# A change to a kernel

A Trainium2 kernel in raw Bass. Each change is traced through the code before it is run; then its result is given, and at the end why.

## The inputs

From the reference program:

~~~python
kernel_name = 'mk_macaron_d1_jaxref_r8_a0e4fb'
~~~

The reference program's inputs, by name, type and shape:

~~~text
L0_attn_x: float32 [8, 512, 128]
L0_attn_wq: float32 [128, 128]
L0_attn_bq: float32 [128]
L0_attn_wk: float32 [128, 128]
L0_attn_bk: float32 [128]
L0_attn_wv: float32 [128, 128]
L0_attn_bv: float32 [128]
L0_attn_wo: float32 [128, 128]
L0_attn_bo: float32 [128]
L0_ffn_W_r: float32 [128, 128]
L0_ffn_W_k: float32 [128, 128]
L0_ffn_W_v: float32 [128, 128]
L0_ffn_mu_r: float32 [128]
L0_ffn_mu_k: float32 [128]
~~~

## The kernel

This version passes the check below. Lines that stand in the diff are not repeated here, as marked.

~~~python
import numpy as np
import concourse.bass as bass
from concourse import mybir
from contextlib import ExitStack
W_R, W_K, W_V, WQ, WK, WV, WO = range(7)
MU_R, MU_K, BQ, BV = range(4)
BK, BO = range(2)
HEADS = 16
LN_EPS = 1e-5
DEN_EPS = 1e-6
def macaron_block(nc: bass.Bass, x: bass.AP, weights: bass.AP, columns: bass.AP, rows: bass.AP, out: bass.AP):
    fp32 = mybir.dt.float32
    bf16 = mybir.dt.bfloat16
    ALU = mybir.AluOpType
    ACT = mybir.ActivationFunctionType
    B, S, D = x.shape
    P = 128
    T = S // P
    DH = D // HEADS
    assert D == P and S == 512
    UNITS = 3 * B
    MV = nc.vector.BN_AGGR_DIM
    def ffn(u):
        return 0 <= u < B or 2 * B <= u < UNITS
    def att(u):
        return B <= u < 2 * B
    def layers(u):
# ... lines 28 to 33 stand in the diff
    with ctx:
        def sb(name, shape, dt=fp32):
            return ctx.enter_context(nc.sbuf_tensor(name, shape, dt))
        def sem(name):
            return ctx.enter_context(nc.semaphore(name))
        X = sb("X", [P, B, T, D])
        W = sb("W", [P, 7, D])
        Wv4 = sb("Wv4", [P, D])
        COL = sb("COL", [P, 4])
        ROW = sb("ROW", [P, 2, D])
        prev_mu = sb("prev_mu", [P, 2])
        bv_heads = sb("bv_heads", [P, D])
        bv_wo = sb("bv_wo", [P, D])
        ident = sb("ident", [P, P])
        head_mask = sb("head_mask", [P, HEADS, DH])
        head_of = sb("head_of", [P, HEADS])
# ... lines 50 to 56 stand in the diff
        stats = ring("stats", 4, [P, T, nc.vector.BN_STATS_DIM])
        mean_var = ring("mean_var", 4, [P, T, MV])
        var_eps = ring("var_eps", 4, [P, T])
        rstd = ring("rstd", 4, [P, T])
        neg_mean = ring("neg_mean", 4, [P, T])
        shift = ring("shift", 4, [P, T])
        xn = ring("xn", 4, [P, T, D])
        xnT = ring("xnT", 3, [P, S])
        xkT = ring("xkT", 2, [P, S])
        xrT = ring("xrT", 2, [P, S])
        kpos = ring("kpos", 2, [P, S])
        kact = ring("kact", 2, [P, S])
        gate = ring("gate", 2, [P, T, D])
        gated = ring("gated", 2, [P, T, D])
        ek = ring("ek", 2, [P, T, D])
        rk = ring("rk", 2, [P, T, D])
        kf = ring("kf", 2, [P, T, D])
        eq = ring("eq", 2, [P, S])
        rq = ring("rq", 2, [P, S])
        qfT = ring("qfT", 2, [P, S])
        gram = ring("gram", 2, [P, D])
        kf2 = ring("kf2", 2, [P, T // 2, D])
        kf1 = ring("kf1", 2, [P, D])
        ksum = ring("ksum", 2, [P, 1])
        ksum_head = ring("ksum_head", 2, [P, HEADS])
        kvT = ring("kvT", 2, [P, D])
        kvo = ring("kvo", 2, [P, D])
        den = ring("den", 2, [P, T, HEADS])
        z = ring("z", 2, [P, T, HEADS])
        z_wide = ring("z_wide", 2, [P, T, HEADS, DH])
        qzT = ring("qzT", 2, [P, S])
        bank = [ctx.enter_context(nc.psum_tensor(f"bank{i}", [P, 512], fp32)) for i in range(8)]
        bank_T = bank[0:2]
        bank_K, bank_R, bank_V = bank[2:4], bank[4:6], bank[6:8]
# ... lines 91 to 97 stand in the diff
        bias_ready = sem("bias_ready")
        bias_step = sem("bias_step")
        setup_done = sem("setup_done")
        stats_done = sem("stats_done")
        mean_var_ready = sem("mean_var_ready")
        var_eps_done = sem("var_eps_done")
        rstd_ready = sem("rstd_ready")
        xn_ready = sem("xn_ready")
        t_ready = sem("t_ready")
        xnT_ready = sem("xnT_ready")
        mu_x_ready = sem("mu_x_ready")
        shift_ready = sem("shift_ready")
        xn_act_ready = sem("xn_act_ready")
        bo_added = sem("bo_added")
        kf2_done = sem("kf2_done")
        kf1_ready = sem("kf1_ready")
        bv_wo_ps_ready = sem("bv_wo_ps_ready")
        bv_wo_ready = sem("bv_wo_ready")
        xk_ready = sem("xk_ready")
        xr_ready = sem("xr_ready")
        k_ready = sem("k_ready")
        r_ready = sem("r_ready")
        kpos_done = sem("kpos_done")
        kact_ready = sem("kact_ready")
        gate_ready = sem("gate_ready")
        v_ready = sem("v_ready")
        gated_ready = sem("gated_ready")
        x_gated = sem("x_gated")
        ak_ready = sem("ak_ready")
        aq_ready = sem("aq_ready")
        ek_ready = sem("ek_ready")
        eq_ready = sem("eq_ready")
        kf_ready = sem("kf_ready")
        qf_ready = sem("qf_ready")
        gram_ps_ready = sem("gram_ps_ready")
        ksum_ps_ready = sem("ksum_ps_ready")
        gram_ready = sem("gram_ready")
        ksum_ready = sem("ksum_ready")
        kvT_ps_ready = sem("kvT_ps_ready")
        kvT_ready = sem("kvT_ready")
        den_ps_ready = sem("den_ps_ready")
        den_done = sem("den_done")
        z_ready = sem("z_ready")
        z_wide_ready = sem("z_wide_ready")
        zT_ready = sem("zT_ready")
        kvo_ps_ready = sem("kvo_ps_ready")
        kvo_ready = sem("kvo_ready")
        qz_ready = sem("qz_ready")
# ... lines 146 to 153 stand in the diff
        @block.sync
        def _(sp):
# ... lines 156 to 162 stand in the diff
        def _(pool):
            nc.gpsimd.memset(ident[:], 0.0).then_inc(pool_step, 1)
            nc.gpsimd.memset(minus_half[:], -0.5).then_inc(pool_step, 1)
# ... lines 166 to 171 stand in the diff
                if u >= 4:
                    pool.wait_ge(xn_act_ready, u - 3)
                nc.gpsimd.tensor_scalar(var_eps[r][:], mean_var[r][:, :, 1], 1.0, LN_EPS, ALU.mult,
                                        ALU.add).then_inc(var_eps_done, 1)
                nc.gpsimd.tensor_scalar(neg_mean[r][:], mean_var[r][:, :, 0], -1.0, 0.0, ALU.mult, ALU.add)
                pool.wait_ge(var_eps_done, u + 1)
# ... lines 178 to 188 stand in the diff
                pool.wait_ge(kf_ready, n)
                if n > 2:
                    pool.wait_ge(ksum_ps_ready, n - 2)
                nc.gpsimd.tensor_tensor(kf2[u % 2][:], k[:, 0:T // 2, :], k[:, T // 2:T, :], ALU.add).then_inc(kf2_done, 1)
# ... lines 193 to 201 stand in the diff
                pool.wait_ge(pool_step, 4)
                for lo in range(2):
                    base, sign = ((0, 1), (DH - 1, -1))[lo]
                    nc.gpsimd.affine_select(out=head_mask[:], in_=head_mask[:], compare_op=ALU.is_ge, fill=0.0,
                                            base=base, pattern=[[-sign * DH, HEADS], [0, DH]],
                                            channel_multiplier=sign).then_inc(masks_made, 1)
                    nc.gpsimd.affine_select(out=head_of[:], in_=head_of[:], compare_op=ALU.is_ge, fill=0.0,
                                            base=base, pattern=[[-sign * DH, HEADS]],
# ... lines 210 to 242 stand in the diff
                    if atts(u) > 3:
# ... lines 244 to 267 stand in the diff
                if n > 2:
# ... lines 269 to 274 stand in the diff
                if n > 2:
                    act.wait_ge(kf_ready, n - 2)
# ... lines 277 to 282 stand in the diff
                if n > 2:
# ... lines 284 to 289 stand in the diff
                if n > 2:
                    act.wait_ge(zT_ready, n - 2)
# ... lines 292 to 323 stand in the diff
                    dve.wait_ge(x_loaded[c], 16)
                elif u < 2 * B:
                    dve.wait_ge(x_gated, c + 1)
                else:
                    dve.wait_ge(x_attended, c + 1)
                if u >= 4:
                    dve.wait_ge(shift_ready, u - 3)
# ... lines 331 to 340 stand in the diff
                if u >= 4:
                    dve.wait_ge(t_ready, u - 3)
                    if att(u - 4):
                        dve.wait_ge(gram_ps_ready, atts(u - 4))
                for t in range(T):
                    if t in act_tiles(u):
                        continue
# ... lines 348 to 353 stand in the diff
                prev = bank_T[u % 2][:, 0:S - 1]
                for mixed, m, ready in ((xkT, MU_K, xk_ready), (xrT, MU_R, xr_ready)):
# ... lines 356 to 361 stand in the diff
                dve.wait_ge(gate_ready, n)
                if n > 2:
                    dve.wait_ge(x_gated, n - 2)
# ... lines 365 to 370 stand in the diff
                if n > 2:
                    dve.wait_ge(gram_ps_ready, n - 2)
# ... lines 373 to 400 stand in the diff
                nc.vector.tensor_scalar(den[u % 2][:].rearrange("p t h -> p (t h)"), bank_d[:, 64:64 + T * HEADS],
# ... lines 402 to 472 stand in the diff
                if u >= 2:
                    if ffn(u - 2):
                        pe.wait_ge(xr_ready, layers(u - 2))
                    else:
                        pe.wait_ge(xnT_ready, atts(u - 2))
# ... lines 478 to 486 stand in the diff
                    pe.wait_ge(ek_ready, B)
# ... lines 488 to 493 stand in the diff
                if n > 2:
                    pe.wait_ge(gate_ready, n - 2)
                if u == 2 * B:
                    pe.wait_ge(eq_ready, B)
                if u == 2 * B + 1:
                    pe.wait_ge(qz_ready, B)
                for t in range(T):
# ... lines 501 to 506 stand in the diff
                if n > 2:
# ... lines 508 to 513 stand in the diff
                    pe.wait_ge(x_attended, B)
                for t in range(T):
# ... lines 516 to 521 stand in the diff
                if n == 1:
                    pe.wait_ge(bias_ready, 1)
# ... lines 524 to 534 stand in the diff
                    pe.wait_ge(gate_ready, B - 1)
# ... lines 536 to 541 stand in the diff
                if n == 1:
                    pe.wait_ge(kpos_done, B)
                if n > 1:
                    pe.wait_ge(kvo_ready, n - 1)
                for t in range(T):
# ... lines 547 to 552 stand in the diff
                if n == 1:
                    pe.wait_ge(gated_ready, B - 1)
# ... lines 555 to 564 stand in the diff
                pe.wait_ge(ksum_ready, n)
                for t in range(T):
# ... lines 567 to 572 stand in the diff
                if n == 1:
                    pe.wait_ge(gate_ready, B)
                if n > 1:
                    pe.wait_ge(qz_ready, n - 1)
                for t in range(T):
# ... lines 578 to 587 stand in the diff
                pe.wait_ge(qz_ready, n)
                if n == 1:
                    pe.wait_ge(gated_ready, B)
                if n > 1:
                    pe.wait_ge(x_attended, n - 1)
                for t in range(T):
# ... lines 594 to 627 stand in the diff
    given = {k: np.ascontiguousarray(v) for k, v in inputs.items()}
    arrays = {
        "x": given["L0_attn_x"],
        "weights": np.concatenate([given[f"L0_ffn_{n}"].T for n in ("W_r", "W_k", "W_v")]
                                  + [given[f"L0_attn_{n}"] for n in ("wq", "wk", "wv", "wo")], axis=0),
        "columns": np.stack([given["L0_ffn_mu_r"], given["L0_ffn_mu_k"], given["L0_attn_bq"], given["L0_attn_bv"]],
                            axis=1),
        "rows": np.stack([given["L0_attn_bk"], given["L0_attn_bo"]], axis=0),
    }
    arrays = {k: np.ascontiguousarray(v) for k, v in arrays.items()}
    nc = bacc.Bacc("TRN2", target_bir_lowering=False, num_devices=1)
    args = [nc.dram_tensor(k, v.shape, mybir.dt.from_np(v.dtype), kind="ExternalInput").ap() for k, v in arrays.items()]
    out = nc.dram_tensor("out", arrays["x"].shape, mybir.dt.float32, kind="ExternalOutput").ap()
    macaron_block(nc, *args, out)
    r = run(nc, [arrays], core_ids=[0])
    return r.results[0]["out"]
~~~

## The check

Each version is built for the chip and then run in the instruction-level simulator with its race detector on. The run must end, and the outputs must be finite and agree with the reference within bounds. A version can fail by a data race, a semaphore race, a deadlock, NaN or inf, wrong values, a read of memory that it has not written, or a refusal by the build. The simulator fills memory that was never written with NaN and refuses most reads of bytes that still belong to an earlier tile. The race detector takes semaphore waits and drains, with what follows from them, as order. Queue order serves between TensorE's matmuls and transposes, except in the row-tile case below; on another engine it does not order a compute instruction's write after an earlier compute instruction's read, whatever the distance. It also counts as data races, when nothing orders them, two engines on one PSUM bank and 32-partition quadrant, reads included; two matmuls from different row tiles of one tiling mode into one bank and quadrant; and two Pool instructions in which different Q7 cores both read or both write the same 16 partitions, the cores being counted from each operand's start partition. A wait on an engine's compute instruction covers its earlier compute instructions. Most reads of SBUF or PSUM bytes last written under another tensor's name are refused, padding included.

## Change 1, to the kernel above

~~~diff
--- before.py
+++ after.py
@@ -28,6 +28,10 @@
         return u + 1 if u < B else B if u < 2 * B else u + 1 - B
     def atts(u):
         return min(max(u + 1 - B, 0), B)
+    def of(kind):
+        return lambda stage: lambda u, *rest: stage(u, *rest) if kind(u) else None
+    def unit(u):
+        return 0 <= u < UNITS
     def act_tiles(u):
         return range(1, T) if att(u) else range(2, T)
     ctx = ExitStack()
@@ -50,7 +54,7 @@
         ones = sb("ones", [P, 1])
         minus_half = sb("minus_half", [P, T])
         third = sb("third", [P, P], bf16)
-        bias_k = sb("bias_k", [P, T, D], bf16)
+        bias_k = sb("bias_k", [P, D], bf16)
         part = [sb(f"part{n}", [P, D], bf16 if n < 2 else fp32) for n in range(4)]
         def ring(name, n, shape):
             return [sb(f"{name}{i}", shape) for i in range(n)]
@@ -91,7 +95,10 @@
         bank_k, bank_q, bank_d = bank[2], bank[4], bank[6]
         bank_g, bank_z, bank_o = bank[3], bank[5], bank[7]
         x_loaded = [sem(f"x_loaded{c}") for c in range(B)]
-        consts_loaded = sem("consts_loaded")
+        columns_loaded = sem("columns_loaded")
+        weights_loaded = sem("weights_loaded")
+        rows_loaded = sem("rows_loaded")
+        x_gated_last = sem("x_gated_last")
         id_made = sem("id_made")
         masks_made = sem("masks_made")
         pool_step = sem("pool_step")
@@ -146,8 +153,8 @@
         o_ready = sem("o_ready")
         x_attended = sem("x_attended")
         stored = sem("stored")
-        N_CONST = 3
-        STEPS = range(-4, UNITS + 1)
+        WARM = 50
+        BY_VECTOR = (UNITS - 1,)
         block = ctx.enter_context(nc.Block())
         def tiles(ap):
             return ap.rearrange("(t p) d -> p t d", p=P)
@@ -156,7 +163,10 @@
             for c in range(B):
                 sp.dma_start(X[:, c], tiles(x[c])).then_inc(x_loaded[c], 16)
             for c in range(B):
-                sp.wait_ge(x_gated, B + c + 1)
+                if 2 * B + c in BY_VECTOR:
+                    sp.wait_ge(x_gated_last, 1)
+                else:
+                    sp.wait_ge(x_gated, B + c + 1)
                 sp.dma_start(tiles(out[c]), X[:, c]).then_inc(stored, 16)
             sp.wait_ge(stored, 16 * B)
         @block.gpsimd
@@ -166,6 +176,7 @@
             pool.wait_ge(pool_step, 2)
             nc.gpsimd.affine_select(out=ident[:], in_=ident[:], compare_op=ALU.not_equal, fill=1.0, base=0,
                                     pattern=[[-1, P]], channel_multiplier=1).then_inc(id_made, 1)
+            @of(unit)
             def rstd_of(u):
                 r = u % 4
                 pool.wait_ge(mean_var_ready, u + 1)
@@ -178,11 +189,15 @@
                 nc.gpsimd.tensor_tensor(rstd[r][:], var_eps[r][:], minus_half[:], ALU.pow).then_inc(rstd_ready, 1)
                 pool.wait_ge(rstd_ready, u + 1)
                 nc.gpsimd.tensor_tensor(shift[r][:], neg_mean[r][:], rstd[r][:], ALU.mult).then_inc(shift_ready, 1)
+            @of(att)
             def add_bo(u):
+                if u == B:
+                    pool.wait_ge(rows_loaded, 16)
                 pool.wait_ge(xn_ready, u + 1)
                 pool.wait_ge(xn_act_ready, u + 1)
                 bo = ROW[:, BO, :].unsqueeze(1).to_broadcast([P, T, D])
                 nc.gpsimd.tensor_tensor(X[:, u % B], X[:, u % B], bo, ALU.add).then_inc(bo_added, 1)
+            @of(att)
             def sum_kf(u):
                 n = atts(u)
                 k = kf[u % 2]
@@ -193,9 +208,21 @@
                 pool.wait_ge(kf2_done, n)
                 nc.gpsimd.tensor_tensor(kf1[u % 2][:], kf2[u % 2][:, 0, :], kf2[u % 2][:, 1, :],
                                         ALU.add).then_inc(kf1_ready, 1)
+            @of(lambda u: ffn(u) and u not in BY_VECTOR)
             def add_gated(u):
                 pool.wait_ge(gated_ready, layers(u))
                 nc.gpsimd.tensor_tensor(X[:, u % B], X[:, u % B], gated[u % 2][:], ALU.add).then_inc(x_gated, 1)
+            def split_bk():
+                pool.wait_ge(rows_loaded, 16)
+                a, b, rest, rest2 = part
+                R = ROW[:, BK, :]
+                nc.gpsimd.tensor_copy(a[:], R).then_inc(bias_step, 1)
+                pool.wait_ge(bias_step, 1)
+                nc.gpsimd.tensor_tensor(rest[:], R, a[:], ALU.subtract).then_inc(bias_step, 1)
+                pool.wait_ge(bias_step, 2)
+                nc.gpsimd.tensor_copy(b[:], rest[:]).then_inc(bias_step, 1)
+                pool.wait_ge(bias_step, 3)
+                nc.gpsimd.tensor_tensor(rest2[:], rest[:], b[:], ALU.subtract).then_inc(bias_step, 1)
             def masks():
                 nc.gpsimd.memset(head_mask[:], 1.0).then_inc(pool_step, 1)
                 nc.gpsimd.memset(head_of[:], 1.0).then_inc(pool_step, 1)
@@ -210,33 +237,54 @@
                                             channel_multiplier=sign).then_inc(masks_made, 1)
                     pool.wait_ge(masks_made, 2 * lo + 2)
             masks()
-            for s in STEPS:
-                if att(s - 1):
-                    sum_kf(s - 1)
-                if ffn(s - 1):
-                    add_gated(s - 1)
-                if 0 <= s + 4 < UNITS:
-                    rstd_of(s + 4)
-                if s == 0:
-                    pool.wait_ge(consts_loaded, 16 * N_CONST)
-                if att(s + 2):
-                    add_bo(s + 2)
+            rstd_of(0)
+            rstd_of(1)
+            rstd_of(2)
+            rstd_of(3)
+            split_bk()
+            rstd_of(4)
+            rstd_of(5)
+            rstd_of(6)
+            for s in range(2, 8):
+                add_gated(s - 2)
+                rstd_of(s + 5)
+            for s in range(8, 16):
+                sum_kf(s - 1)
+                add_gated(s - 2)
+                rstd_of(s + 5)
+                add_bo(s - 1)
+            sum_kf(15)
+            rstd_of(21)
+            add_bo(15)
+            rstd_of(22)
+            for s in range(18, 22):
+                add_gated(s - 2)
+                rstd_of(s + 5)
+            add_gated(20)
+            add_gated(21)
+            add_gated(22)
         @block.scalar
         def _(act):
-            act.dma_start(COL[:], columns).then_inc(consts_loaded, 16)
-            act.dma_start(W[:], weights.rearrange("(i p) d -> p i d", p=P)).then_inc(consts_loaded, 16)
-            act.dma_start(ROW[:], rows.partition_broadcast(P)).then_inc(consts_loaded, 16)
-            def normalize(u):
-                r, c = u % 4, u % B
-                act.wait_ge(shift_ready, u + 1)
-                if u >= 4:
-                    act.wait_ge(t_ready, u - 3)
-                    if att(u - 4):
-                        act.wait_ge(gram_ps_ready, atts(u - 4))
-                for t in act_tiles(u):
-                    last = nc.scalar.activation(xn[r][:, t, :], X[:, c, t, :], ACT.Identity,
-                                                bias=shift[r][:, t:t + 1], scale=rstd[r][:, t:t + 1])
-                last.then_inc(xn_act_ready, 1)
+            act.dma_start(COL[:], columns).then_inc(columns_loaded, 16)
+            act.dma_start(W[:], weights.rearrange("(i p) d -> p i d", p=P)).then_inc(weights_loaded, 16)
+            act.dma_start(ROW[:], rows.partition_broadcast(P)).then_inc(rows_loaded, 16)
+            @of(unit)
+            def normalize(u, n):
+                r, c, mine = u % 4, u % B, act_tiles(u)
+                if n >= len(mine):
+                    return
+                if n == 0:
+                    act.wait_ge(shift_ready, u + 1)
+                    if u >= 4:
+                        act.wait_ge(t_ready, u - 3)
+                        if att(u - 4):
+                            act.wait_ge(gram_ps_ready, atts(u - 4))
+                t = mine[n]
+                done = nc.scalar.activation(xn[r][:, t, :], X[:, c, t, :], ACT.Identity,
+                                            bias=shift[r][:, t:t + 1], scale=rstd[r][:, t:t + 1])
+                if t == T - 1:
+                    done.then_inc(xn_act_ready, 1)
+            @of(unit)
             def take_xnT(u):
                 act.wait_ge(t_ready, u + 1)
                 if att(u):
@@ -244,24 +292,29 @@
                         act.wait_ge(aq_ready, atts(u) - 3)
                     nc.scalar.activation(xnT[u % 3][:], bank_T[u % 2][:], ACT.Copy).then_inc(xnT_ready, 1)
                 else:
+                    if u == 0:
+                        act.wait_ge(columns_loaded, 16)
                     if layers(u) > 2:
                         act.wait_ge(k_ready, layers(u) - 2)
                         act.wait_ge(r_ready, layers(u) - 2)
                     nc.scalar.activation(xkT[u % 2][:], bank_T[u % 2][:], ACT.Copy, scale=COL[:, MU_K:MU_K + 1])
                     nc.scalar.activation(xrT[u % 2][:], bank_T[u % 2][:], ACT.Copy,
                                          scale=COL[:, MU_R:MU_R + 1]).then_inc(mu_x_ready, 1)
+            @of(ffn)
             def relu_k(u):
                 n = layers(u)
                 act.wait_ge(k_ready, n)
                 if n > 2:
                     act.wait_ge(kact_ready, n - 2)
                 nc.scalar.activation(kpos[u % 2][:], bank_K[u % 2][:], ACT.Relu).then_inc(kpos_done, 1)
+            @of(ffn)
             def square_k(u):
                 n = layers(u)
                 act.wait_ge(kpos_done, n)
                 if n > 2:
                     act.wait_ge(v_ready, n - 2)
                 nc.scalar.activation(kact[u % 2][:], kpos[u % 2][:], ACT.Square).then_inc(kact_ready, 1)
+            @of(ffn)
             def gate_of(u):
                 n = layers(u)
                 act.wait_ge(r_ready, n)
@@ -269,6 +322,7 @@
                     act.wait_ge(gated_ready, n - 2)
                 nc.scalar.activation(gate[u % 2][:].rearrange("p t d -> p (t d)"), bank_R[u % 2][:], ACT.Tanh,
                                      scale=0.5).then_inc(gate_ready, 1)
+            @of(att)
             def features_k(u):
                 n = atts(u)
                 act.wait_ge(ak_ready, n)
@@ -277,6 +331,7 @@
                 flat = [r[u % 2][:].rearrange("p t d -> p (t d)") for r in (ek, rk)]
                 nc.scalar.activation(flat[0], bank_k[:], ACT.Exp)
                 nc.scalar.activation(flat[1], bank_k[:], ACT.Relu).then_inc(ek_ready, 1)
+            @of(att)
             def features_q(u):
                 n = atts(u)
                 act.wait_ge(aq_ready, n)
@@ -284,6 +339,7 @@
                     act.wait_ge(qf_ready, n - 2)
                 nc.scalar.activation(eq[u % 2][:], bank_q[:], ACT.Exp, bias=COL[:, BQ:BQ + 1])
                 nc.scalar.activation(rq[u % 2][:], bank_q[:], ACT.Relu, bias=COL[:, BQ:BQ + 1]).then_inc(eq_ready, 1)
+            @of(att)
             def widen_z(u):
                 n = atts(u)
                 act.wait_ge(z_ready, n)
@@ -292,32 +348,80 @@
                 nc.scalar.activation(z_wide[u % 2][:].rearrange("p t h e -> p (t h) e"),
                                      z[u % 2][:].rearrange("p t h -> p (t h)").unsqueeze(2).to_broadcast([P, T * HEADS, DH]),
                                      ACT.Copy).then_inc(z_wide_ready, 1)
+            @of(att)
             def take_gram(u):
                 n = atts(u)
                 act.wait_ge(gram_ps_ready, n)
                 nc.scalar.activation(gram[u % 2][:], bank_g[:, 0:D], ACT.Copy).then_inc(gram_ready, 1)
-            for s in STEPS:
-                if s == -2:
-                    act.wait_ge(consts_loaded, 16 * N_CONST)
-                if ffn(s):
-                    relu_k(s)
-                    square_k(s)
-                    gate_of(s)
-                if att(s):
-                    features_k(s)
-                    features_q(s)
-                if 0 <= s + 2 < UNITS:
-                    take_xnT(s + 2)
-                if att(s):
-                    take_gram(s)
-                if att(s - 1):
-                    widen_z(s - 1)
-                if 0 <= s + 3 < UNITS:
-                    normalize(s + 3)
+            normalize(0, 0)
+            normalize(0, 1)
+            normalize(1, 0)
+            normalize(1, 1)
+            take_xnT(0)
+            normalize(2, 0)
+            normalize(2, 1)
+            take_xnT(1)
+            normalize(3, 0)
+            relu_k(0)
+            normalize(3, 1)
+            square_k(0)
+            gate_of(0)
+            take_xnT(2)
+            normalize(4, 0)
+            relu_k(1)
+            normalize(4, 1)
+            square_k(1)
+            gate_of(1)
+            take_xnT(3)
+            for s in range(2, 8):
+                normalize(s + 3, 0)
+                relu_k(s)
+                normalize(s + 3, 1)
+                normalize(s + 3, 2)
+                square_k(s)
+                gate_of(s)
+                take_xnT(s + 2)
+            for s in range(8, 16):
+                normalize(s + 3, 0)
+                normalize(s + 3, 1)
+                normalize(s + 3, 2)
+                features_k(s)
+                features_q(s)
+                widen_z(s - 1)
+                take_xnT(s + 2)
+                take_gram(s)
+            normalize(19, 0)
+            relu_k(16)
+            normalize(19, 1)
+            square_k(16)
+            gate_of(16)
+            widen_z(15)
+            take_xnT(18)
+            normalize(20, 0)
+            relu_k(17)
+            normalize(20, 1)
+            square_k(17)
+            gate_of(17)
+            take_xnT(19)
+            for s in range(18, 22):
+                normalize(s + 3, 0)
+                relu_k(s)
+                normalize(s + 3, 1)
+                normalize(s + 3, 2)
+                square_k(s)
+                gate_of(s)
+                take_xnT(s + 2)
+            relu_k(22)
+            square_k(22)
+            gate_of(22)
+            relu_k(23)
+            square_k(23)
+            gate_of(23)
         @block.vector
         def _(dve):
             nc.vector.memset(ones[:], 1.0)
             nc.vector.memset(third[:], 1.0 / 32).then_inc(setup_done, 1)
+            @of(unit)
             def stats_of(u):
                 r, c = u % 4, u % B
                 if u < B:
@@ -331,10 +435,14 @@
                 for t in range(T):
                     last = nc.vector.bn_stats(stats[r][:, t, :], X[:, c, t, :])
                 last.then_inc(stats_done, 1)
+            @of(unit)
+            def gather_stats(u):
+                r = u % 4
                 dve.wait_ge(stats_done, u + 1)
                 for t in range(T):
                     last = nc.vector.bn_aggr(mean_var[r][:, t, :], stats[r][:, t, :])
                 last.then_inc(mean_var_ready, 1)
+            @of(unit)
             def normalize(u):
                 r, c = u % 4, u % B
                 dve.wait_ge(rstd_ready, u + 1)
@@ -348,6 +456,7 @@
                     last = nc.vector.tensor_scalar(xn[r][:, t, :], X[:, c, t, :], mean_var[r][:, t, 0:1],
                                                    rstd[r][:, t:t + 1], ALU.subtract, ALU.mult)
                 last.then_inc(xn_ready, 1)
+            @of(ffn)
             def mix(u):
                 n = layers(u)
                 dve.wait_ge(mu_x_ready, n)
@@ -356,6 +465,7 @@
                     rest = mixed[u % 2][:, 1:S]
                     nc.vector.scalar_tensor_tensor(out=rest, in0=prev, scalar=prev_mu[:, m:m + 1], in1=rest,
                                                    op0=ALU.mult, op1=ALU.add).then_inc(ready, 1)
+            @of(ffn)
             def gate_values(u):
                 n = layers(u)
                 dve.wait_ge(v_ready, n)
@@ -365,6 +475,7 @@
                 nc.vector.scalar_tensor_tensor(out=gated[u % 2][:].rearrange("p t d -> p (t d)"),
                                                in0=gate[u % 2][:].rearrange("p t d -> p (t d)"), scalar=1.0,
                                                in1=bank_V[u % 2][:], op0=ALU.add, op1=ALU.mult).then_inc(gated_ready, 1)
+            @of(att)
             def features_k(u):
                 n = atts(u)
                 dve.wait_ge(ek_ready, n)
@@ -373,28 +484,33 @@
                     dve.wait_ge(kf2_done, n - 2)
                 nc.vector.scalar_tensor_tensor(out=kf[u % 2][:], in0=ek[u % 2][:], scalar=1.0, in1=rk[u % 2][:],
                                                op0=ALU.min, op1=ALU.add).then_inc(kf_ready, 1)
+            @of(att)
             def features_q(u):
                 n = atts(u)
                 dve.wait_ge(eq_ready, n)
                 nc.vector.scalar_tensor_tensor(out=qfT[u % 2][:], in0=eq[u % 2][:], scalar=1.0, in1=rq[u % 2][:],
                                                op0=ALU.min, op1=ALU.add).then_inc(qf_ready, 1)
+            @of(att)
             def spread_ksum(u):
                 n = atts(u)
                 dve.wait_ge(ksum_ps_ready, n)
                 nc.vector.tensor_copy(ksum[u % 2][:], bank_d[:, 0:1])
                 nc.vector.tensor_scalar(ksum_head[u % 2][:], head_of[:], bank_d[:, 0:1], None,
                                         ALU.mult).then_inc(ksum_ready, 1)
+            @of(att)
             def take_kvo(u):
                 n = atts(u)
                 dve.wait_ge(kvo_ps_ready, n)
                 dve.wait_ge(ksum_ready, n)
                 nc.vector.scalar_tensor_tensor(out=kvo[u % 2][:], in0=bv_wo[:], scalar=ksum[u % 2][:], in1=bank_g[:, 0:D],
                                                op0=ALU.mult, op1=ALU.add).then_inc(kvo_ready, 1)
+            @of(att)
             def mask_kv(u):
                 n = atts(u)
                 dve.wait_ge(kvT_ps_ready, n)
                 nc.vector.tensor_tensor(kvT[u % 2][:], bank_g[:, 0:D], head_mask[:].rearrange("p h e -> p (h e)"),
                                         ALU.mult).then_inc(kvT_ready, 1)
+            @of(att)
             def z_of(u):
                 n = atts(u)
                 dve.wait_ge(den_ps_ready, n)
@@ -402,71 +518,120 @@
                                         DEN_EPS, None, ALU.add).then_inc(den_done, 1)
                 dve.wait_ge(den_done, n)
                 nc.vector.reciprocal(z[u % 2][:], den[u % 2][:]).then_inc(z_ready, 1)
+            @of(att)
             def scale_q(u):
                 n = atts(u)
                 dve.wait_ge(zT_ready, n)
                 nc.vector.tensor_tensor(qzT[u % 2][:], qfT[u % 2][:], bank_z[:], ALU.mult).then_inc(qz_ready, 1)
+            @of(att)
             def add_attended(u):
                 n = atts(u)
                 dve.wait_ge(o_ready, n)
                 dve.wait_ge(bo_added, n)
                 xc = X[:, u % B].rearrange("p t d -> p (t d)")
                 nc.vector.tensor_tensor(xc, xc, bank_o[:], ALU.add).then_inc(x_attended, 1)
-            def split_bk():
-                a, b, rest, rest2 = part
-                R = ROW[:, BK, :]
-                nc.vector.tensor_copy(a[:], R).then_inc(bias_step, 1)
-                dve.wait_ge(bias_step, 1)
-                nc.vector.tensor_tensor(rest[:], R, a[:], ALU.subtract).then_inc(bias_step, 1)
-                dve.wait_ge(bias_step, 2)
-                nc.vector.tensor_copy(b[:], rest[:]).then_inc(bias_step, 1)
-                dve.wait_ge(bias_step, 3)
-                nc.vector.tensor_tensor(rest2[:], rest[:], b[:], ALU.subtract).then_inc(bias_step, 1)
+            @of(lambda u: u in BY_VECTOR)
+            def add_gated(u):
+                dve.wait_ge(gated_ready, layers(u))
+                c = u % B
+                nc.vector.tensor_tensor(X[:, c], X[:, c], gated[u % 2][:], ALU.add).then_inc(x_gated_last, 1)
+            def constants_of_columns():
+                dve.wait_ge(columns_loaded, 16)
+                nc.vector.tensor_scalar(prev_mu[:], COL[:, 0:2], -1.0, 1.0, ALU.mult, ALU.add).then_inc(setup_done, 1)
+                dve.wait_ge(setup_done, 2)
+                dve.wait_ge(masks_made, 4)
+                nc.vector.tensor_scalar(bv_heads[:], head_mask[:].rearrange("p h e -> p (h e)"), COL[:, BV:BV + 1],
+                                        None, ALU.mult).then_inc(setup_done, 1)
+            def quarter_of_Wv():
+                dve.wait_ge(weights_loaded, 16)
+                nc.vector.tensor_scalar(Wv4[:], W[:, W_V, :], 0.25, None, ALU.mult).then_inc(setup_done, 1)
+            def stack_bk():
                 dve.wait_ge(bias_step, 4)
-                for q, p in enumerate((a, b, rest2)):
+                for q, p in enumerate((part[0], part[1], part[3])):
                     rows32 = slice(32 * q, 32 * q + 32)
-                    nc.vector.tensor_copy(bias_k[rows32], p[rows32].unsqueeze(1).to_broadcast([32, T, D]))
+                    nc.vector.tensor_copy(bias_k[rows32], p[rows32])
                 nc.vector.memset(bias_k[96:128], 0.0).then_inc(bias_ready, 1)
-            for s in STEPS:
-                if s == -2:
-                    dve.wait_ge(consts_loaded, 16 * N_CONST)
-                    nc.vector.tensor_scalar(prev_mu[:], COL[:, 0:2], -1.0, 1.0, ALU.mult, ALU.add)
-                    nc.vector.tensor_scalar(Wv4[:], W[:, W_V, :], 0.25, None, ALU.mult).then_inc(setup_done, 1)
-                    dve.wait_ge(masks_made, 4)
-                    nc.vector.tensor_scalar(bv_heads[:], head_mask[:].rearrange("p h e -> p (h e)"), COL[:, BV:BV + 1],
-                                            None, ALU.mult).then_inc(setup_done, 1)
-                if s == -1:
-                    dve.wait_ge(setup_done, 3)
-                if s == 0:
-                    split_bk()
-                if s == 1:
-                    dve.wait_ge(bv_wo_ps_ready, 1)
-                    nc.vector.tensor_copy(bv_wo[:], bank[7][:, 0:D]).then_inc(bv_wo_ready, 1)
-                if att(s - 1):
-                    mask_kv(s - 1)
-                if ffn(s + 1):
-                    mix(s + 1)
-                if att(s):
-                    features_k(s)
-                if att(s - 1):
-                    spread_ksum(s - 1)
-                    take_kvo(s - 1)
-                if 0 <= s + 4 < UNITS:
-                    stats_of(s + 4)
-                if att(s - 1):
-                    z_of(s - 1)
-                if att(s):
-                    features_q(s)
-                if att(s - 1):
-                    scale_q(s - 1)
-                if 0 <= s + 3 < UNITS:
-                    normalize(s + 3)
-                if ffn(s):
-                    gate_values(s)
-                if att(s - 1):
-                    add_attended(s - 1)
+            def take_bv_wo():
+                dve.wait_ge(bv_wo_ps_ready, 1)
+                nc.vector.tensor_copy(bv_wo[:], bank[7][:, 0:D]).then_inc(bv_wo_ready, 1)
+            stats_of(0)
+            gather_stats(0)
+            stats_of(1)
+            gather_stats(1)
+            normalize(0)
+            stats_of(2)
+            gather_stats(2)
+            normalize(1)
+            stats_of(3)
+            gather_stats(3)
+            normalize(2)
+            constants_of_columns()
+            mix(0)
+            stats_of(4)
+            gather_stats(4)
+            quarter_of_Wv()
+            mix(1)
+            stats_of(5)
+            normalize(3)
+            gather_stats(5)
+            take_bv_wo()
+            mix(2)
+            stats_of(6)
+            normalize(4)
+            gather_stats(6)
+            gate_values(0)
+            stack_bk()
+            for s in range(2, 8):
+                mix(s + 1)
+                stats_of(s + 5)
+                normalize(s + 3)
+                gather_stats(s + 5)
+                gate_values(s - 1)
+            for s in range(8, 16):
+                scale_q(s - 2)
+                mask_kv(s - 1)
+                stats_of(s + 5)
+                normalize(s + 3)
+                gather_stats(s + 5)
+                spread_ksum(s - 1)
+                take_kvo(s - 1)
+                features_k(s)
+                z_of(s - 1)
+                features_q(s)
+                add_attended(s - 2)
+                mix(s + 1)
+                gate_values(s - 1)
+            scale_q(14)
+            mask_kv(15)
+            spread_ksum(15)
+            take_kvo(15)
+            z_of(15)
+            mix(17)
+            stats_of(21)
+            normalize(19)
+            gather_stats(21)
+            add_attended(14)
+            scale_q(15)
+            mix(18)
+            stats_of(22)
+            normalize(20)
+            gather_stats(22)
+            add_attended(15)
+            gate_values(16)
+            for s in range(18, 22):
+                mix(s + 1)
+                stats_of(s + 5)
+                normalize(s + 3)
+                gather_stats(s + 5)
+                gate_values(s - 1)
+            mix(23)
+            gate_values(21)
+            gate_values(22)
+            gate_values(23)
+            add_gated(23)
         @block.tensor
         def _(pe):
+            @of(unit)
             def transpose_x(u):
                 pe.wait_ge(xn_ready, u + 1)
                 pe.wait_ge(xn_act_ready, u + 1)
@@ -478,9 +643,12 @@
                 for t in range(T):
                     last = nc.tensor.transpose(bank_T[u % 2][:, t * P:(t + 1) * P], xn[u % 4][:, t, :], ident[:])
                 last.then_inc(t_ready, 1)
+            @of(ffn)
             def ffn_k(u):
                 n = layers(u)
                 pe.wait_ge(xk_ready, n)
+                if u == 0:
+                    pe.wait_ge(weights_loaded, 16)
                 if n > 2:
                     pe.wait_ge(kpos_done, n - 2)
                 if u == 2 * B:
@@ -488,6 +656,7 @@
                 if u == 2 * B + 1:
                     pe.wait_ge(kvo_ready, B)
                 nc.tensor.matmul(bank_K[u % 2][:], W[:, W_K, :], xkT[u % 2][:], start=True, stop=True).then_inc(k_ready, 1)
+            @of(ffn)
             def ffn_r(u):
                 n = layers(u)
                 pe.wait_ge(xr_ready, n)
@@ -501,6 +670,7 @@
                     last = nc.tensor.matmul(bank_R[u % 2][:, t * P:(t + 1) * P], xrT[u % 2][:, t * P:(t + 1) * P],
                                             W[:, W_R, :], start=True, stop=True)
                 last.then_inc(r_ready, 1)
+            @of(ffn)
             def ffn_v(u):
                 n = layers(u)
                 pe.wait_ge(kact_ready, n)
@@ -508,6 +678,8 @@
                     pe.wait_ge(gated_ready, n - 2)
                 if u == 2 * B:
                     pe.wait_ge(den_done, B)
+                if u == 0:
+                    pe.wait_ge(setup_done, 4)
                 if u == 1:
                     pe.wait_ge(bv_wo_ready, 1)
                 if u == 2 * B + 1:
@@ -516,6 +688,7 @@
                     last = nc.tensor.matmul(bank_V[u % 2][:, t * P:(t + 1) * P], kact[u % 2][:, t * P:(t + 1) * P],
                                             Wv4[:], start=True, stop=True)
                 last.then_inc(v_ready, 1)
+            @of(att)
             def att_k(u):
                 n = atts(u)
                 pe.wait_ge(xnT_ready, n)
@@ -524,11 +697,12 @@
                     pe.wait_ge(kpos_done, B - 1)
                 if n > 1:
                     pe.wait_ge(ek_ready, n - 1)
-                nc.tensor.matmul(bank_k[:], third[:], bias_k[:].rearrange("p t d -> p (t d)"), start=True, stop=False)
+                nc.tensor.matmul(bank_k[:], third[:], bias_k[:].unsqueeze(1).to_broadcast([P, T, D]), start=True, stop=False)
                 for t in range(T):
                     last = nc.tensor.matmul(bank_k[:, t * P:(t + 1) * P], xnT[u % 3][:, t * P:(t + 1) * P],
                                             W[:, WK, :], start=False, stop=(t == T - 1))
                 last.then_inc(ak_ready, 1)
+            @of(att)
             def att_q(u):
                 n = atts(u)
                 if n == 1:
@@ -536,6 +710,7 @@
                 if n > 1:
                     pe.wait_ge(eq_ready, n - 1)
                 nc.tensor.matmul(bank_q[:], W[:, WQ, :], xnT[u % 3][:], start=True, stop=True).then_inc(aq_ready, 1)
+            @of(att)
             def att_gram(u):
                 n = atts(u)
                 pe.wait_ge(kf_ready, n)
@@ -547,6 +722,7 @@
                     last = nc.tensor.matmul(bank_g[:, 0:D], xn[u % 4][:, t, :], kf[u % 2][:, t, :],
                                             start=(t == 0), stop=(t == T - 1))
                 last.then_inc(gram_ps_ready, 1)
+            @of(att)
             def att_ksum(u):
                 n = atts(u)
                 pe.wait_ge(kf1_ready, n)
@@ -555,10 +731,12 @@
                 if n > 1:
                     pe.wait_ge(den_done, n - 1)
                 nc.tensor.matmul(bank_d[:, 0:1], kf1[u % 2][:], ones[:], start=True, stop=True).then_inc(ksum_ps_ready, 1)
+            @of(att)
             def att_kv(u):
                 n = atts(u)
                 pe.wait_ge(gram_ready, n)
                 nc.tensor.matmul(bank_g[:, 0:D], W[:, WV, :], gram[u % 2][:], start=True, stop=True).then_inc(kvT_ps_ready, 1)
+            @of(att)
             def att_den(u):
                 n = atts(u)
                 pe.wait_ge(qf_ready, n)
@@ -567,6 +745,7 @@
                     last = nc.tensor.matmul(bank_d[:, 64 + t * HEADS:64 + (t + 1) * HEADS],
                                             qfT[u % 2][:, t * P:(t + 1) * P], ksum_head[u % 2][:], start=True, stop=True)
                 last.then_inc(den_ps_ready, 1)
+            @of(att)
             def att_z(u):
                 n = atts(u)
                 pe.wait_ge(z_wide_ready, n)
@@ -578,10 +757,12 @@
                     last = nc.tensor.transpose(bank_z[:, t * P:(t + 1) * P],
                                                z_wide[u % 2][:, t].rearrange("p h e -> p (h e)"), ident[:])
                 last.then_inc(zT_ready, 1)
+            @of(att)
             def att_kvo(u):
                 n = atts(u)
                 pe.wait_ge(kvT_ready, n)
                 nc.tensor.matmul(bank_g[:, 0:D], kvT[u % 2][:], W[:, WO, :], start=True, stop=True).then_inc(kvo_ps_ready, 1)
+            @of(att)
             def att_out(u):
                 n = atts(u)
                 pe.wait_ge(kvo_ready, n)
@@ -594,34 +775,71 @@
                     last = nc.tensor.matmul(bank_o[:, t * P:(t + 1) * P], qzT[u % 2][:, t * P:(t + 1) * P],
                                             kvo[u % 2][:], start=True, stop=True)
                 last.then_inc(o_ready, 1)
+            def keep_warm(n):
+                for _ in range(n):
+                    nc.tensor.matmul(bank[7][:, 0:P], third[:], third[:], start=True, stop=True)
+            def bv_by_wo():
+                pe.wait_ge(setup_done, 3)
+                pe.wait_ge(weights_loaded, 16)
+                nc.tensor.matmul(bank[7][:, 0:D], bv_heads[:], W[:, WO, :], start=True, stop=True).then_inc(bv_wo_ps_ready, 1)
+            pe.wait_ge(setup_done, 1)
+            keep_warm(WARM)
             pe.wait_ge(id_made, 1)
-            for s in STEPS:
-                if s == 0:
-                    pe.wait_ge(setup_done, 3)
-                    nc.tensor.matmul(bank[7][:, 0:D], bv_heads[:], W[:, WO, :], start=True, stop=True).then_inc(bv_wo_ps_ready, 1)
-                if att(s - 1):
-                    att_kv(s - 1)
-                if ffn(s):
-                    ffn_k(s)
-                    ffn_r(s)
-                if att(s):
-                    att_k(s)
-                if att(s - 1):
-                    att_ksum(s - 1)
-                    att_kvo(s - 1)
-                if att(s):
-                    att_q(s)
-                if att(s - 1):
-                    att_den(s - 1)
-                if 0 <= s + 2 < UNITS:
-                    transpose_x(s + 2)
-                if ffn(s):
-                    ffn_v(s)
-                if att(s):
-                    att_gram(s)
-                if att(s - 1):
-                    att_z(s - 1)
-                    att_out(s - 1)
+            transpose_x(0)
+            keep_warm(10)
+            transpose_x(1)
+            keep_warm(15)
+            ffn_k(0)
+            ffn_r(0)
+            bv_by_wo()
+            transpose_x(2)
+            ffn_k(1)
+            ffn_r(1)
+            transpose_x(3)
+            ffn_v(0)
+            for s in range(2, 8):
+                ffn_k(s)
+                ffn_r(s)
+                transpose_x(s + 2)
+                ffn_v(s - 1)
+            for s in range(8, 16):
+                att_kv(s - 1)
+                att_k(s)
+                att_ksum(s - 1)
+                att_kvo(s - 1)
+                att_q(s)
+                att_den(s - 1)
+                att_out(s - 2)
+                transpose_x(s + 2)
+                ffn_v(s - 1)
+                att_gram(s)
+                att_z(s - 1)
+            att_kv(15)
+            ffn_k(16)
+            ffn_r(16)
+            att_ksum(15)
+            att_kvo(15)
+            att_den(15)
+            att_out(14)
+            transpose_x(18)
+            att_z(15)
+            ffn_k(17)
+            ffn_r(17)
+            att_out(15)
+            transpose_x(19)
+            ffn_v(16)
+            for s in range(18, 22):
+                ffn_k(s)
+                ffn_r(s)
+                transpose_x(s + 2)
+                ffn_v(s - 1)
+            ffn_k(22)
+            ffn_r(22)
+            ffn_v(21)
+            ffn_k(23)
+            ffn_r(23)
+            ffn_v(22)
+            ffn_v(23)
 def kernel(**inputs):
     import concourse.bacc as bacc
     from concourse.bass_utils import run_bass_kernel_spmd as run
~~~

### Trace

1. Hunks in order.
- Helpers `of` and `unit` guard stage calls.
- `bias_k` shrinks from [P,T,D] to [P,D] bf16.
- `consts_loaded` splits into `columns_loaded`, `weights_loaded`, `rows_loaded`; `x_gated_last` is new.
- `WARM`, `BY_VECTOR=(23,)` appear and SP's store wait branches.
- Pool: `add_bo` gains a rows wait, `split_bk` moves in, the schedule is explicit.
- ACT: `normalize(u, n)` does one tile per call; `take_xnT` waits for columns; new schedule.
- DVE: `stats_of` splits off `gather_stats`; `add_gated(23)`, three constant helpers, `stack_bk`, `take_bv_wo`; `scale_q` and `add_attended` lag two units.
- PE: weight and `setup_done` waits, broadcast `bias_k` operand, `keep_warm` into bank[7], `att_out` lags two, `ffn_v` lags one.

2. Does every stage run once per unit? `W_V` layers give UNITS=24 if B=8, which the literal schedules assume. Pool `rstd_of`: 0..6, 7..12, 13..20, 21, 22, then 23 (24..26 filtered by `unit`). `add_gated`: 0..5, 6..7, 16..19, 20, 21, 22. `sum_kf` 8..14, 15; `add_bo` 8..14, 15. ACT `take_xnT`: 0..3, 4..9, 10..17, 18, 19, 20..23. DVE `mix`: 0..2, 3..7, 16, 17, 18, 19..22, 23. `gate_values`: 0, 1..6, 7, 16, 17..20, 21..23. PE `ffn_v`: 0, 1..6, 7, 16, 17..20, 21, 22, 23; `att_out`: 8..13, 14, 15. All are complete and ascending, so the counters keep their meaning.

3. ACT `normalize`: FFN `act_tiles` is (2,3), so n=0,1 suffice; attention has (1,2,3), and units 8..15 fall in loops that call n=0,1,2. `if t == T - 1` increments `xn_act_ready` once, on the last tile. Waits sit at n==0, ahead of the others on the same queue.

4. Constants. `setup_done` is raised only by DVE: `third` 1, `prev_mu` 2, `bv_heads` 3, `Wv4` 4. `keep_warm` waits 1, `bv_by_wo` waits 3 and weights, `ffn_v(0)` waits 4. `mix(0)` reads `prev_mu` after DVE's own wait for 2. `masks_made` 4 comes from `masks()`, before `rstd_of(0)`. COL on ACT follows `columns_loaded`; W on PE follows the wait in `ffn_k(0)`; ROW follows `rows_loaded` on Pool. Each new semaphore is full before its data is read.

5. `split_bk` on Pool: four instructions, each waiting on `bias_step` of the previous, all in SBUF. DVE's `stack_bk` waits 4, copies three 32-row bands, clears 96:128, raises `bias_ready`; `att_k(8)` waits for it. The sum over 32 equal rows times 1/32 is unchanged.

6. Moving operand `bias_k[:].unsqueeze(1).to_broadcast([P, T, D])`: dim 0 remains partitions, later dims are element steps 0 and 1, 4*128=512 columns, one bank. The output is [P,512] while the operand is three-dimensional. The Trainium skill does not say a zero step is barred here; its partition rule is kept. Element counts and order agree; the builder's shape test is the residual risk.

7. Bank 7: warm matmuls write first, `bv_by_wo` on the same queue next, `take_bv_wo` reads, `ffn_v(1)` waits `bv_wo_ready`. The three `keep_warm` calls precede `bv_by_wo`, so none overwrites it.

8. Phase changes. `att_k(8)` waits `kpos_done` 7 for bank 2; `att_q(8)` `gate_ready` 7; gram(8) `kpos_done` 8; `att_ksum(8)` `gated_ready` 7; `att_out(8)` `gated_ready` 8, raised by `gate_values(7)` at DVE s=8. Return: `ffn_k(16)` waits `ek_ready` 8, `ffn_k(17)` `kvo_ready` 8, `ffn_r(17)` `qz_ready` 8, `ffn_v(16)` `den_done` 8, `ffn_v(17)` `x_attended` 8. Closed.

9. Does the longer lag break `qfT`? At s=10, `scale_q(8)` reads `qfT[0]` and `features_q(10)` writes it, both on DVE, where queue order is insufficient. PE no longer waits `qz_ready` 1 before `att_q(10)`. Between the two, however, `gather_stats(15)` waits `stats_done` 16, raised by `stats_of(15)`, issued after `scale_q(8)`; that wait covers it. It holds to s=15, where `stats_of(20)` exists. PE's `att_den(8)` precedes `att_q(10)`.

10. `qzT`: `scale_q(10)` waits `zT_ready` 3 from `att_z(10)` at s=11; `att_out(8)` ran at s=10. For 15, `att_out(14)` precedes `att_z(15)`, more than needed. `kvo`: `take_kvo(10)` waits `att_kvo(10)` at s=11, after `att_out(8)`. `kvT`, `gram`, `ksum_head` have their older PE readers ahead of the increment. Safe.

11. Statistics rings. `stats_of(u)` waits `shift_ready` u-3, which follows `gather_stats(u-4)`. `gather_stats(u)` overwrites `mean_var`; its `stats_done` wait covers DVE `normalize(u-4)`, issued earlier (gather 4 follows normalize 0, gather 7 follows normalize 3). `rstd_of(u)` waits `mean_var_ready` for DVE's reader and `xn_act_ready` u-3 for ACT's.

12. X. `add_bo(8)` at Pool s=9 waits both xn counters; `add_attended(8)` at DVE s=10 waits `bo_added` 1. `stats_of(16)` at s=11 waits `x_attended` 1. Unit 23 waits `gated_ready` 16 and raises `x_gated_last`; SP uses it for c=7 and `x_gated` 9..15 for the rest; Pool gives 15 in total. `gate_values(23)` needs `x_gated` 14, available.

13. Deadlock around s=16. PE ffn(16) needs `mix(16)`, last-but-one in DVE s=15; its predecessor `add_attended(13)` needs `att_out(13)`, in PE s=15. ACT `widen_z(15)` needs `z_of(15)`, which needs `att_den(15)`, ahead of `att_out(14)`. `att_out(14)` needs `qz_ready` 7 from `scale_q(14)`. `att_z(15)` then frees `scale_q(15)`, then `ffn_r(17)`, `att_out(15)`, `add_attended(15)`. `stats_of(22)` needs 7, after `add_attended(14)`; `stats_of(23)` needs 8, next. No cycle.

14. Start: ACT `take_xnT(2)` needs `transpose_x(2)`, after `bv_by_wo`, which needs columns, masks and weights. DVE `take_bv_wo` precedes `mix(2)`; PE reaches it after `mix(0)`. Tail: `gate_of(23)` needs `gated_ready` 14, and `gate_values(21)` depends only on earlier work. Both drain.

15. Forecast: no certain fault stands. The riskiest new access is the `features_q` write of `qfT` after the later-placed `scale_q` read, closed by `dve.wait_ge(stats_done, u + 1)` in `gather_stats`. The remaining doubt is the build's acceptance of the broadcast matmul operand.

Verdict before the run: it passes the check (chance of passing: 85 in 100).

### Result

The version passed the check.

## Why change 1 passed

A near version failed with a data race:

~~~text
RaceCondition: Single-core race (core 0)
READ(COL) without proper synchronization with prior op WRITE(COL) that updates columns_loaded to 16, but this READ only waited on columns_loaded >= 0. The prior op is SDMA packets on HWDGE queue of Activation (qActDynamicHW) engines 0,1,2,3,4,5,6,7,8,9,10,11,12,13,14,15 (#0 on engine 0).
Prior Instruction I-390 : ACT DMACopy out=[dt.float32@COL_set:[[4, 128], [1, 4]]] in=[dt.float32@columns_set:[[4, 128], [1, 4]]] queue=qActDynamicHW mode=Copy oob_is_err=True cce_op=AluOpType.bypass single_packet=False ant_dge_precooked=True  update:S[columns_loaded]+=16
[cut]
~~~

From that version to this one:

~~~diff
--- before.py
+++ after.py
@@ -224,9 +224,4 @@
                 pool.wait_ge(bias_step, 3)
                 nc.gpsimd.tensor_tensor(rest2[:], rest[:], b[:], ALU.subtract).then_inc(bias_step, 1)
-                pool.wait_ge(bias_step, 4)
-                for q, p in enumerate((a, b, rest2)):
-                    rows32 = slice(32 * q, 32 * q + 32)
-                    nc.gpsimd.tensor_copy(bias_k[rows32], p[rows32])
-                nc.gpsimd.memset(bias_k[96:128], 0.0).then_inc(bias_ready, 1)
             def masks():
                 nc.gpsimd.memset(head_mask[:], 1.0).then_inc(pool_step, 1)
@@ -298,4 +293,6 @@
                     nc.scalar.activation(xnT[u % 3][:], bank_T[u % 2][:], ACT.Copy).then_inc(xnT_ready, 1)
                 else:
+                    if u == 0:
+                        act.wait_ge(columns_loaded, 16)
                     if layers(u) > 2:
                         act.wait_ge(k_ready, layers(u) - 2)
@@ -549,4 +546,10 @@
                 dve.wait_ge(weights_loaded, 16)
                 nc.vector.tensor_scalar(Wv4[:], W[:, W_V, :], 0.25, None, ALU.mult).then_inc(setup_done, 1)
+            def stack_bk():
+                dve.wait_ge(bias_step, 4)
+                for q, p in enumerate((part[0], part[1], part[3])):
+                    rows32 = slice(32 * q, 32 * q + 32)
+                    nc.vector.tensor_copy(bias_k[rows32], p[rows32])
+                nc.vector.memset(bias_k[96:128], 0.0).then_inc(bias_ready, 1)
             def take_bv_wo():
                 dve.wait_ge(bv_wo_ps_ready, 1)
@@ -578,4 +581,5 @@
             gather_stats(6)
             gate_values(0)
+            stack_bk()
             for s in range(2, 8):
                 mix(s + 1)
~~~

The easiest break is the split of `consts_loaded`. In the old kernel ACT ran `act.wait_ge(consts_loaded, 16 * N_CONST)` before its first read of `COL`. The change removes that wait, so on each engine a wait that covers the load has to come before the first read.

On ACT the first reader is `take_xnT(0)`, with `scale=COL[:, MU_K:MU_K + 1]`. Its `t_ready` wait covers only the normalise and transpose path, which never touches `COL`. ACT issues the `COL` DMA itself, but issue order is not completion; the Trainium skill's DMA page says that data has landed only at the full semaphore count. The line that holds it is `act.wait_ge(columns_loaded, 16)` under `if u == 0:`.

The near version lacks exactly that line. The message names `READ(COL)`, the write by I-390, and a read that "only waited on columns_loaded >= 0". It does not print the reader; it is likely the first scaled activation of `take_xnT(0)`. Later ACT reads of `COL` follow on the same queue after this wait. DVE has its own wait in `constants_of_columns`. The deciding rule comes from the message and that page.

The near version also stacked `bias_k` on Pool. The message says nothing of that, and its effect alone is not run.

On a chip. No chip run of this version is shown, and a pass in the simulator leaves that open.

The trace in hindsight. The forecast was right. Step 4 decides it: "COL on ACT follows `columns_loaded`", though it does not single out `take_xnT(0)` as the first ACT reader. Step 9 closes the `qfT` reuse correctly.

False: step 1, "three constant helpers, `stack_bk`, `take_bv_wo`". The diff adds two besides those named, `constants_of_columns` and `quarter_of_Wv`, four in all.

False: step 2, "`W_V` layers give UNITS=24". `W_V` is weight index 2; the code has `UNITS = 3 * B`. B=8 comes from `B, S, D = x.shape` with `L0_attn_x` [8, 512, 128]; the literal schedules imply it too.

The pass settles the doubt of steps 6 and 15: the build accepts the broadcast `bias_k` operand. It also shows no deadlock on the simulated run, as steps 13 and 14 argued.

To carry over. When one combined load semaphore is split into one per tensor, find on each engine the first reader of each tensor and check that a wait that covers that tensor's full DMA count, directly or through another engine that waited for it, comes before it, also on the engine that issued the DMA.
